# Two-layer graph network with layer and batch normalisation over 64 graphs

A Trainium2 kernel in raw Bass, and a series of changes to it. Each change is traced through the code, then its result is given.

The kernel runs five hand-written engine programs over 64 graphs of 128 nodes, two graphs per loop trip, with buffers chosen by the graph's parity `par`. In each graph TensorE fills the `d_bank` banks with 48 units of differences, ScalarE and VectorE turn even and odd units into indicators in two rings of four, and TensorE contracts these into `s_bank`. GpSimd splits values into parts, forms `hm` from the copied sums for every graph but the last, and applies the layer norm whose statistics VectorE computes. A tail then forms batch statistics and works through eight groups of eight graphs: a projection in `x_bank`, a product with `at_all` in `a_bank`, a residual, a second norm and the store of `x_all`. Counting semaphores order the engines against each other, with thresholds computed from the graph or group number.

## The inputs

The reference program's inputs, by name, type and shape:

~~~text
x: float32 [64, 128, 64]
adj: float32 [64, 128, 128]
L0_gnn_W1: float32 [128, 192]
L0_gnn_b1: float32 [192]
L0_gnn_W2: float32 [192, 64]
L0_gnn_b2: float32 [64]
L1_gnn_gamma: float32 [64]
L1_gnn_beta: float32 [64]
L1_gnn_W: float32 [64, 64]
L1_gnn_b: float32 [64]
~~~

## The kernel

This version passes the check below. Parts that the changes do not touch are left out, as marked.

~~~python
import concourse.bass as bass
from concourse import mybir
from contextlib import ExitStack
def gnn_kernel(nc, x, adj, W1, b1, W2, b2, gamma, beta, W, bvec, out):
    f32, bf16 = mybir.dt.float32, mybir.dt.bfloat16
    ALU, ACT, AX = mybir.AluOpType, mybir.ActivationFunctionType, mybir.AxisListType
    NB, N, F = x.shape
    H = W1.shape[1]
    EPS = 1e-5
    HU = 4
    UNITS = H // HU
    SETS = 8
    C1, HQ = 3, 2
    HH = H // 2
    HALF_UNITS = UNITS // 2
    PARTS = 3
    PROWS, QROWS = PARTS, PARTS * HU
    QP0 = PROWS * SETS
    BANKS = 4
    LAG = 4
    RING = 4
    BIG = float(2 ** 60)
    PAIRS = NB // 2
    EU = UNITS // 2
    WLOADS, QSTORES = SETS, C1
    assert UNITS == SETS * C1 * HQ and N == 128 and 2 * F == 128
    ctx = ExitStack()
    with ctx:
        def sb(name, shape, dt=f32):
            return ctx.enter_context(nc.sbuf_tensor(name, shape, dt))
        def sem(name):
            return ctx.enter_context(nc.semaphore(name))
        GB = 8
        GROUPS = NB // GB
# ... lines 35 to 103 left out
        d_bank = [ctx.enter_context(nc.psum_tensor(f"d_bank{i}", [128, 512], f32)) for i in range(BANKS)]
        s_bank = [ctx.enter_context(nc.psum_tensor(f"s_bank{i}", [128, 512], f32)) for i in range(2)]
        bx = ctx.enter_context(nc.psum_tensor("bx", [128, 512], f32))
        by = ctx.enter_context(nc.psum_tensor("by", [128, 512], f32))
        x_bank = [d_bank[0], d_bank[1], s_bank[0], s_bank[1]]
        a_bank = [d_bank[2], d_bank[3], bx, by]
        q_dram = [nc.dram_tensor(f"q_scratch{i}", (SETS, HU, PARTS, C1, HQ * N), f32, kind="Internal").ap()
                  for i in range(2)]
        p_dram = [nc.dram_tensor(f"p_scratch{i}", (PARTS, HH, HQ * N), f32, kind="Internal").ap()
# ... lines 113 to 131 left out
        hmt_psum, hmt_copied, l0_psum, l0_added = (sem(n) for n in ("hmt_psum", "hmt_copied", "l0_psum", "l0_added"))
        ln_step, x1_ready, x1_kept = sem("ln_step"), sem("x1_ready"), sem("x1_kept")
        x1t_psum, x1t_copied = sem("x1t_psum"), sem("x1t_copied")
        t_step, q_step, pow_consts = sem("t_step"), sem("q_step"), sem("pow_consts")
        var_ready, rstd_step, rstd_ready = sem("var_ready"), sem("rstd_step"), sem("rstd_ready")
        bn_var, bn_rstd = sem("bn_var"), sem("bn_rstd")
        stats_made, bn_ready, bn_comb, wbn_ready, e_psum = sem("stats_made"), sem("bn_ready"), sem("bn_comb"), sem("wbn_ready"), sem("e_psum")
        shift_ready, e_ready = sem("shift_ready"), sem("e_ready")
        rs_ready, less_ready, at_scaled = sem("rs_ready"), sem("less_ready"), sem("at_scaled")
        nmask_made, ones_made, centred = sem("nmask_made"), sem("ones_made"), sem("centred")
        nsd_made = sem("nsd_made")
        xw_psum, xe_ready, ax_psum = sem("xw_psum"), sem("xe_ready"), sem("ax_psum")
        zz_ready, zl_ready = sem("zz_ready"), sem("zl_ready")
        y2_ready, g_mv_ready = sem("y2_ready"), sem("g_mv_ready")
        g_step, g_ready, yf_ready = sem("g_step"), sem("g_ready"), sem("yf_ready")
        out_stored = sem("out_stored")
        block = ctx.enter_context(nc.Block())
        def hi(ap):
            return ap.bitcast(bf16)
        def graphs(eng, program):
            program(0, 0, True, False)
            program(1, 1, False, False)
            with eng.Fori(1, PAIRS - 1) as pair:
                program(2 * pair, 0, False, False)
                program(2 * pair + 1, 1, False, False)
            program(NB - 2, 0, False, False, True)
            program(NB - 1, 1, False, True, True)
        @block.sync
        def _(sp):
            sp.dma_start(x_in[:, :, :], x[0:2].rearrange("b j f -> j b f")).then_inc(x_loaded, 16)
            w1_v = W1.rearrange("(t f) h -> f t h", t=2)
# ... lines 163 to 169 left out
            def value(v):
                if isinstance(v, int):
                    return v
                reg = sp.alloc_register()
                sp.reg_mov(reg, v)
                return sp.snap(reg, donate=True)
            def counts(n):
                return {"parts": value(n + 1), "wq_before": value(16 * WLOADS * (n - 1)),
                        "mv_before": value(16 * (n - 1)), "d_before": value(EU * (n - 1)),
                        "q_stored": value(16 * QSTORES * (n + 1)), "p_stored": value(16 * (n + 1))}
# ... lines 180 to 202 left out
            operands(counts(0), 0, True)
            def graph(b, par, first, last, last_pair=False):
                ahead, done, pairs_done = value(b + 2), value(b + 1), value(b // 2 + 1)
                cnt = counts(b + 1)
                if not last_pair:
                    sp.wait_ge(at_psum, done)
                    sp.wait_ge(d_done, done)
                    sp.dma_start(a_in[par][:, :], adj[bass.ds(ahead, 1)].rearrange("a j k -> (a j) k"))\
                        .then_inc(a_loaded[par], 16)
                if par == 0 and not last_pair:
                    sp.wait_ge(xt_psum, pairs_done)
                    sp.dma_start(x_in[:, :, :], x[bass.ds(ahead, 2)].rearrange("b j f -> j b f"))\
                        .then_inc(x_loaded, 16)
                if not last:
                    operands(cnt, 1 - par, first)
                if first:
                    sp.dma_start(x_all[:, :, :], x.rearrange("b j f -> j b f")).then_inc(x_all_in, 16)
                    for i in range(2):
                        rows = slice(F * i, F * i + F)
                        sp.dma_start(lw[rows], W).then_inc(l1_in, 16)
                        sp.dma_start(gb[rows, 0:1], gamma.rearrange("(c a) -> c a", a=1)).then_inc(l1_in, 16)
                        sp.dma_start(gb[rows, 1:2], beta.rearrange("(c a) -> c a", a=1)).then_inc(l1_in, 16)
                    sp.dma_start(lb_row[:, :], bvec.rearrange("(a h) -> a h", a=1)).then_inc(l1_in, 16)
            graphs(sp, graph)
            for g in range(GROUPS):
                sp.wait_ge(yf_ready, g + 1)
                sp.dma_start(out[GB * g:GB * g + GB].rearrange("b j o -> j b o"), x_all[:, GB * g:GB * g + GB])\
                    .then_inc(out_stored, 16)
            sp.wait_ge(out_stored, 16 * GROUPS)
        @block.gpsimd
        def _(pool):
            steps = [0]
            def link(ins):
                steps[0] += 1
                ins.then_inc(pool_step, 1)
                pool.wait_ge(pool_step, steps[0])
            link(nc.gpsimd.memset(ident[:, :], 0.0))
            nc.gpsimd.affine_select(out=ident[:, :], in_=ident[:, :], compare_op=ALU.not_equal, fill=1.0,
                                    base=0, pattern=[[-1, 128]], channel_multiplier=1).then_inc(ident_ready, 1)
            link(nc.gpsimd.memset(pat_w[:, :], 0.0))
            for i in range(PROWS):
                link(nc.gpsimd.affine_select(out=pat_w[:, :], in_=pat_w[:, :], compare_op=ALU.not_equal, fill=1.0,
                                             base=-SETS * i, pattern=[[-1, SETS]], channel_multiplier=1))
            rows = SETS * PARTS
            link(nc.gpsimd.memset(pat_m[:, :], 1.0))
            link(nc.gpsimd.affine_select(out=pat_m[:, :], in_=pat_m[:, :], compare_op=ALU.is_ge, fill=0.0,
                                         base=-QP0, pattern=[[-rows, HU]], channel_multiplier=1))
            nc.gpsimd.affine_select(out=pat_m[:, :], in_=pat_m[:, :], compare_op=ALU.is_ge, fill=0.0,
                                    base=QP0 + rows - 1, pattern=[[rows, HU]], channel_multiplier=-1)\
                .then_inc(pats_ready, 1)
            nc.gpsimd.memset(ones_n[:, :], 1.0).then_inc(ones_made, 1)
            for i in range(2):
                nc.gpsimd.memset(qn[i][:, PARTS], 1.0).then_inc(qn_ones, 1)
            nc.gpsimd.memset(eps[:, :], EPS).then_inc(pow_consts, 1)
            nc.gpsimd.memset(half_down[:, :], -0.5).then_inc(pow_consts, 1)
            def split_t(n, par):
                for t in (1, 0):
                    pool.wait_ge(t_copied, 2 * n + 2 - t)
                    for i in range(1, PARTS):
                        part = tparts[par][:, i, t].rearrange("p q k -> p (q k)")
                        before = tparts[par][:, i - 1, t].rearrange("p q k -> p (q k)")
                        if i == 2:
                            pool.wait_ge(t_step, 2 * n + (1 if t else 2))
                        nc.gpsimd.tensor_tensor(part, before, hi(before)[:, 1::2], ALU.subtract)\
                            .then_inc(t_step if i == 1 else tq_split if t else tp_split, 1)
            def split_q(n, par):
                pool.wait_ge(pq_copied, n + 1)
                nc.gpsimd.tensor_tensor(pn[par][:, :], pn[par][:, :], b1_all[:, :], ALU.add).then_inc(q_step, 1)
                for i in range(1, PARTS):
                    t = qn[par]
                    if i == 2:
                        pool.wait_ge(q_step, 2 * n + 2)
                    nc.gpsimd.tensor_tensor(t[:, i], t[:, i - 1], hi(t[:, i - 1])[:, 1::2], ALU.subtract)\
                        .then_inc(q_step if i == 1 else q_split, 1)
            def degree_power(n, par):
                pool.wait_ge(d_done, n + 1)
                nc.gpsimd.tensor_tensor(rs_now[par][:, :], d_now[par][:, :], half_down[:, 0:1], ALU.pow)\
                    .then_inc(rs_ready, 1)
            def subtract_identity(n):
                pool.wait_ge(at_copied, n + 1)
                if not (isinstance(n, int) and n == 0):
                    pool.wait_ge(at_scaled, n)
                nc.gpsimd.tensor_tensor(at_less[:, :], at_raw[:, :], ident[:, :], ALU.subtract)\
                    .then_inc(less_ready, 1)
            def complement(n, par):
                pool.wait_ge(masks_made, n + 1)
                nc.gpsimd.tensor_tensor(nmask[par][:, :], ones_n[:, :], mask[par][:, :], ALU.subtract)\
                    .then_inc(nmask_made, 1)
            def finish_hm(o, par, first):
                pool.wait_ge(s_copied, 2 * o + 2)
                if not first:
                    pool.wait_ge(hmt_psum, o)
                nc.gpsimd.tensor_tensor(hm[:, :, :], pn[par][:, :].rearrange("p (t h) -> p t h", t=2),
                                        sums[par][:, :, PARTS], ALU.mult).then_inc(hm_step, 1)
                for i in range(PARTS):
                    pool.wait_ge(hm_step, PARTS * o + i + 1)
                    nc.gpsimd.tensor_tensor(hm[:, :, :], hm[:, :, :], sums[par][:, :, i], ALU.subtract)\
                        .then_inc(hm_ready if i == PARTS - 1 else hm_step, 1)
            def apply_norm(o, par):
                nc.gpsimd.tensor_tensor(x1[:, par], x1[:, par], ln_mv[:, 0:1].broadcast_to([128, F]), ALU.subtract)\
                    .then_inc(centred, 1)
                pool.wait_ge(centred, o + 1)
                pool.wait_ge(rstd_ready, o + 1)
                nc.gpsimd.tensor_tensor(x1[:, par], x1[:, par], ln_rstd[:, 0:1].broadcast_to([128, F]), ALU.mult)\
                    .then_inc(x1_ready, 1)
            def rstd(o):
                pool.wait_ge(var_ready, o + 1)
                nc.gpsimd.tensor_tensor(ln_var[:, :], ln_mv[:, 1:2], eps[:, 0:1], ALU.add).then_inc(rstd_step, 1)
                pool.wait_ge(rstd_step, o + 1)
                nc.gpsimd.tensor_tensor(ln_rstd[:, :], ln_var[:, :], half_down[:, 0:1], ALU.pow)\
                    .then_inc(rstd_ready, 1)
            split_t(0, 0)
            pool.wait_ge(pow_consts, 2)
            degree_power(0, 0)
            pool.wait_ge(ones_made, 1)
            complement(0, 0)
            subtract_identity(0)
            pool.wait_ge(bias_ready, 1)
            split_q(0, 0)
            def graph(b, par, first, last, last_pair=False):
                if not last:
                    split_t(b + 1, 1 - par)
                    degree_power(b + 1, 1 - par)
                if not first:
                    finish_hm(b - 1, 1 - par, isinstance(b, int) and b == 1)
                if not last:
                    subtract_identity(b + 1)
                if not first:
                    rstd(b - 1)
                    apply_norm(b - 1, 1 - par)
                if not last:
                    complement(b + 1, 1 - par)
                    split_q(b + 1, 1 - par)
                if par == 0 and not first:
                    keep_x1(b)
            def keep_x1(b):
                pool.wait_ge(x1_ready, b)
                pool_copy = nc.gpsimd.tensor_copy(x_all[:, bass.ds(b - 2, 2)], x1[:, :, :])
                pool_copy.then_inc(x1_kept, 1)
            graphs(pool, graph)
            rstd(NB - 1)
            apply_norm(NB - 1, 1)
            keep_x1(NB)
            pool.wait_ge(bn_var, 1)
            nc.gpsimd.tensor_tensor(bn[:, 4:5], bn[:, 3:4], half_down[:, 0:1], ALU.pow).then_inc(bn_rstd, 1)
            def add_x(g):
                pool.wait_ge(zl_ready, g + 1)
                if g == 0:
                    pool.wait_ge(x1_kept, PAIRS)
                nc.gpsimd.tensor_tensor(x_all[:, GB * g:GB * g + GB], zz[g], x_all[:, GB * g:GB * g + GB], ALU.add)\
                    .then_inc(y2_ready, 1)
            def scale_shift(g):
                i = g % 2
                pool.wait_ge(g_mv_ready, g + 1)
                if g >= 2:
                    pool.wait_ge(yf_ready, g - 1)
                nc.gpsimd.tensor_tensor(g_scale[i][:, :], g_mv[i][:, :, 1], half_down[:, 0:GB], ALU.pow)\
                    .then_inc(g_step, 1)
                pool.wait_ge(g_step, g + 1)
                nc.gpsimd.tensor_tensor(g_shift[i][:, :], g_mv[i][:, :, 0], g_scale[i][:, :], ALU.mult)\
                    .then_inc(g_ready, 1)
            for g in range(GROUPS + 1):
                if g < GROUPS:
# ... lines 366 to 369 left out
        def _(act):
            def fill_mv(i):
                nc.scalar.activation(mv[i][:, :, :, :, :].rearrange("p h c q k -> p h (c q k)"),
                                     pat_m[:, :].unsqueeze(2).broadcast_to([128, HU, C1 * HQ * N]), ACT.Copy)\
                    .then_inc(mv_init[i], 1)
            def fill_wq(i, c):
                nc.scalar.activation(wq[i][:, c].rearrange("p s q k -> p s (q k)"),
                                     pat_w[:, :].unsqueeze(2).broadcast_to([128, SETS, HQ * N]), ACT.Copy)\
                    .then_inc(wq_init[i], 1)
            def copy_xt(pair):
                act.wait_ge(xt_psum, pair + 1)
                nc.scalar.activation(xt[:, :], by[:, 0:N], ACT.Copy).then_inc(xt_copied, 1)
            def copy_t_q(n, par, first_use):
                act.wait_ge(t_psum, n + 1)
                if not first_use:
                    act.wait_ge(q_stored, 16 * QSTORES * (n - 1))
                    act.wait_ge(p_stored, 16 * (n - 1))
                nc.scalar.activation(tparts[par][:, 0, 1].rearrange("p q k -> p (q k)"),
                                     bx[0:HH, HQ * N:2 * HQ * N], ACT.Copy).then_inc(t_copied, 1)
            def copy_t_p(par):
                for q in range(HQ):
                    ins = nc.scalar.activation(tparts[par][:, 0, 0, q], bx[0:HH, N * q:N * q + N], ACT.Identity,
                                               bias=b1t_all[:, q:q + 1])
                ins.then_inc(t_copied, 1)
            def copy_at(n, first_use):
                act.wait_ge(at_psum, n + 1)
                if not first_use:
                    act.wait_ge(masks_made, n)
                    act.wait_ge(less_ready, n)
                nc.scalar.activation(at_raw[:, :], by[:, 0:N], ACT.Copy).then_inc(at_copied, 1)
            def scale_at(n, par):
                act.wait_ge(less_ready, n + 1)
                act.wait_ge(rs_ready, n + 1)
                nc.scalar.activation(at_all[:, bass.ds(n, 1)].rearrange("p a k -> p (a k)"), at_less[:, :],
                                     ACT.Identity, scale=rs_now[par][:, 0:1]).then_inc(at_scaled, 1)
            def copy_pq(n, par, first_use):
                act.wait_ge(pq_psum, n + 1)
                if not first_use:
                    act.wait_ge(contracted, UNITS * (n - 1))
                    act.wait_ge(hm_ready, n - 1)
                nc.scalar.activation(pn[par][:, :], bx[:, 0:H], ACT.Copy)
                nc.scalar.activation(qn[par][:, 0], bx[:, H:2 * H], ACT.Copy).then_inc(pq_copied, 1)
            def copy_sums(b, par, half, first_use):
                act.wait_ge(contracted, UNITS * b + HALF_UNITS * (half + 1))
                if not first_use and half == 0:
                    act.wait_ge(hm_ready, b - 1)
                nc.scalar.activation(sums[par][:, half].rearrange("p i h -> p (i h)"),
                                     s_bank[half][:, 0:(PARTS + 1) * HH], ACT.Copy).then_inc(s_copied, 1)
            def copy_hmt(o, first_use):
                act.wait_ge(hmt_psum, o + 1)
                if not first_use:
                    act.wait_ge(l0_psum, o)
                nc.scalar.activation(hm_t[:, :, :].rearrange("p t k -> p (t k)"), by[0:HH, 0:2 * N], ACT.Copy)\
                    .then_inc(hmt_copied, 1)
            def copy_x1t(pair):
                act.wait_ge(x1t_psum, pair + 1)
                nc.scalar.activation(x1t_all[:, bass.ds(pair, 1)].rearrange("p a k -> p (a k)"), by[:, 0:N], ACT.Copy)\
                    .then_inc(x1t_copied, 1)
# ... lines 428 to 439 left out
            nc.scalar.preload_act_table(ACT.Sigmoid)
            def graph(b, par, first, last, last_pair=False):
                for v in range(EU):
                    act.wait_ge(d_for_act, EU * b + v + 1)
                    if not (first and v < RING):
                        act.wait_ge(contracted, UNITS * b + 2 * (v - RING) + 1)
                    nc.scalar.activation(ind_a[v % RING][:, :], d_bank[2 * v % BANKS][:, :], ACT.Sigmoid, scale=BIG)\
                        .then_inc(act_ind, 1)
                    if v == 0 and not last:
                        copy_t_q(b + 1, 1 - par, first)
                    if v == 1 and not last:
                        copy_t_p(1 - par)
                    if v == 4 and not first:
                        copy_sums(b - 1, 1 - par, 1, True)
                    if v == 6 and not last:
                        copy_at(b + 1, False)
                    if v == 9 and first:
                        scale_at(0, 0)
                    if v == 21 and not last:
                        scale_at(b + 1, 1 - par)
                    if v == 11 and not first:
                        copy_hmt(b - 1, isinstance(b, int) and b == 1)
                    if v == 14:
                        copy_sums(b, par, 0, isinstance(b, int) and b < 2)
                    if v == 17 and not last:
                        copy_pq(b + 1, 1 - par, first)
                    if v == 19 and par == 0 and not last_pair:
                        copy_xt(b // 2 + 1)
                    if v == 23 and par == 0 and not first:
                        copy_x1t(b // 2 - 1)
            graphs(act, graph)
            copy_sums(NB - 1, 1, 1, True)
            copy_hmt(NB - 1, False)
            copy_x1t(PAIRS - 1)
            def copy_xe(g):
                act.wait_ge(xw_psum, g + 1)
                nc.scalar.activation(xe[g].rearrange("p b f -> p (b f)"), x_bank[g % 4][:, :], ACT.Copy)\
                    .then_inc(xe_ready, 1)
            def normalise(g):
                act.wait_ge(g_ready, g + 1)
                for k in range(GB):
                    y = x_all[:, GB * g + k]
                    ins = nc.scalar.activation(y, y, ACT.Identity, bias=g_shift[g % 2][:, k:k + 1],
                                               scale=g_scale[g % 2][:, k:k + 1])
                ins.then_inc(yf_ready, 1)
            AHEAD = 5
            for g in range(AHEAD):
                copy_xe(g)
            for g in range(GROUPS):
                if g + AHEAD < GROUPS:
                    copy_xe(g + AHEAD)
                normalise(g)
        @block.vector
        def _(dve):
            steps = [0]
            def link(ins):
                steps[0] += 1
                ins.then_inc(dve_step, 1)
                dve.wait_ge(dve_step, steps[0])
            nc.vector.memset(ones[:, :], 1.0)
            nc.vector.memset(ones_bf[:, :], 1.0)
            for i in range(2):
                nc.vector.memset(w_nat[i][:, :, :], 0.0)
                nc.vector.memset(w_t[i][:, :, :, :], 0.0)
            link(nc.vector.memset(w_bn[:, :, :], 0.0))
            dve.wait_ge(ident_ready, 1)
            nc.vector.tensor_scalar(neg_big[:, :], ident[:, :], -BIG, None, ALU.mult)
# ... lines 507 to 512 left out
            def even_units(ap, a, b):
                return ap.rearrange("p (v k h) -> p v k h", k=2, h=HU)[:, a:b, 0]
# ... lines 515 to 518 left out
            link(ins)
            def reorder(dst, src):
                for q in range(HQ):
                    ins = nc.vector.tensor_copy(
                        dst[:, q].rearrange("p (m c) -> p c m", c=C1),
                        src.rearrange("p (c q m) -> p c q m", c=C1, q=HQ)[:, :, q])
                return ins
            def weights(i):
                rows = slice(F * i, F * i + F)
                for t in range(2):
                    ins = reorder(w_t[i][rows, t], w_diff[rows, t])
                ins.then_inc(w_t_ready, 1)
                nc.vector.tensor_copy(w_nat[i][rows, 0], w_sign[rows, 0])
                nc.vector.tensor_copy(w_nat[i][rows, 1], w_raw[rows, 1]).then_inc(weights_ready, 1)
            def fill_wq(i, c):
                dve.wait_ge(pats_ready, 1)
                nc.vector.tensor_copy(wq[i][:, c].rearrange("p s q k -> p s (q k)"),
                                      pat_w[:, :].unsqueeze(2).broadcast_to([128, SETS, HQ * N]))\
                    .then_inc(wq_init[i], 1)
# ... lines 538 to 548 left out
            def degree(n, par):
                dve.wait_ge(a_loaded[par], 16 * (n // 2 + 1))
                nc.vector.tensor_reduce(d_now[par][:, :], a_in[par][:, :], AX.X, ALU.add).then_inc(d_done, 1)
            def make_masks(n, par):
                dve.wait_ge(at_copied, n + 1)
                at = at_raw[:, :]
                nc.vector.tensor_scalar(mask[par][:, :], at, 0.0, None, ALU.is_gt).then_inc(masks_made, 1)
            def negative_root(n, par):
                dve.wait_ge(rs_ready, n + 1)
                nc.vector.scalar_tensor_tensor(out=nsd_all[:, bass.ds(n, 1)], in0=d_now[par][:, :], scalar=-1.0,
                                               in1=rs_now[par][:, :], op0=ALU.mult, op1=ALU.mult)\
                    .then_inc(nsd_made, 1)
            def norm_step(o, par, k):
                xo = x_all[:, bass.ds(o, 1)].rearrange("p a f -> p (a f)")
                if k == 0:
                    dve.wait_ge(l0_psum, o + 1)
                    if isinstance(o, int) and o == 0:
                        dve.wait_ge(x_all_in, 16)
                    if par == 0 and not (isinstance(o, int) and o == 0):
                        dve.wait_ge(x1_kept, o // 2)
                        dve.wait_ge(x1t_psum, o // 2)
                    nc.vector.tensor_tensor(x1[:, par], xo, bx[:, 0:F], ALU.add).then_inc(l0_added, 1)
                elif k == 1:
                    dve.wait_ge(l0_added, o + 1)
                    nc.vector.bn_stats(ln_stats[:, :], x1[:, par]).then_inc(ln_step, 1)
                elif k == 2:
                    nc.vector.bn_aggr(ln_mv[:, :], ln_stats[:, :]).then_inc(var_ready, 1)
            degree(0, 0)
            make_masks(0, 0)
            weights(1)
            negative_root(0, 0)
            for c in range(C1 - 1):
                fill_wq(1, c)
            def graph(b, par, first, last, last_pair=False):
                for w in range(EU):
                    if w == 16 and not first:
                        if not (isinstance(b, int) and b == 1):
                            dve.wait_ge(x1_ready, b - 1)
                        dve.wait_ge(ln_step, b)
                    dve.wait_ge(d_for_dve, EU * b + w + 1)
                    if not (first and w < RING):
                        dve.wait_ge(contracted, UNITS * b + 2 * (w - RING) + 2)
                    nc.vector.scalar_tensor_tensor(
                        out=ind_v[w % RING][:, :].rearrange("p (h k) -> p h k", k=N),
                        in0=d_bank[(2 * w + 1) % BANKS][:, :].rearrange("p (h k) -> p h k", k=N), scalar=0.0,
                        in1=mask[par][:, :].unsqueeze(1).broadcast_to([128, HU, N]),
                        op0=ALU.is_gt, op1=ALU.mult).then_inc(dve_ind, 1)
                    if w == 0 and not last:
                        degree(b + 1, 1 - par)
                    if w in (14, 15, 16) and not first:
                        norm_step(b - 1, 1 - par, w - 14)
                    if w == 17 and not last:
                        make_masks(b + 1, 1 - par)
                    if w == 11 and not last:
                        negative_root(b + 1, 1 - par)
                    if last_pair and w % 6 == 5 and (w // 6 < 3 or last):
                        chunk_stats(4 * par + w // 6 - par)
            def chunk_stats(i):
                w = PAIRS * N // 8
                dve.wait_ge(x1t_copied, (i + 1) * PAIRS // 8)
                nc.vector.bn_stats(bn_st[:, i], x1t_all[:, :, :].rearrange("p a k -> p (a k)")[:, w * i:w * i + w])\
                    .then_inc(stats_made, 1)
            graphs(dve, graph)
            link(nc.vector.memset(havg[:, :], 0.0))
            link(nc.vector.memset(hdif[:, :], 0.0))
            for i in range(2):
                for j in range(2):
                    r, c = slice(F * i, F * i + F), slice(F * j, F * j + F)
                    src = ident[r, r]
                    link(nc.vector.tensor_scalar(havg[r, c], src, 0.5, None, ALU.mult))
                    link(nc.vector.tensor_scalar(hdif[r, c], src, -0.5 if i else 0.5, None, ALU.mult))
            dve.wait_ge(s_copied, 2 * NB)
            dve.wait_ge(hmt_psum, NB - 1)
            dve.wait_ge(hm_ready, NB - 1)
            link(nc.vector.tensor_tensor(hm[:, :, :], pn[1][:, :].rearrange("p (t h) -> p t h", t=2),
                                         sums[1][:, :, PARTS], ALU.mult))
            for i in range(PARTS):
                ins = nc.vector.tensor_tensor(hm[:, :, :], hm[:, :, :], sums[1][:, :, i], ALU.subtract)
                if i < PARTS - 1:
                    link(ins)
            ins.then_inc(hm_ready, 1)
            for k in range(3):
                if k == 2:
                    dve.wait_ge(x1_ready, NB - 1)
                    dve.wait_ge(ln_step, NB)
                norm_step(NB - 1, 1, k)
            chunk_stats(7)
            dve.wait_ge(stats_made, 8)
            nc.vector.bn_aggr(bn_mv[:, :], bn_st[:, :, :].rearrange("p a b -> p (a b)")).then_inc(bn_ready, 1)
            dve.wait_ge(bn_comb, 1)
            link(nc.vector.tensor_copy(bn[:, 0:3], bx[:, 0:3]))
            link(nc.vector.tensor_tensor(bn[:, 3:4], bn[:, 2:3], bn[:, 2:3], ALU.mult))
            nc.vector.tensor_scalar(bn[:, 3:4], bn[:, 3:4], bn[:, 1:2], EPS, ALU.add, ALU.add).then_inc(bn_var, 1)
            dve.wait_ge(bn_rstd, 1)
            dve.wait_ge(l1_in, 112)
# ... lines 644 to 663 left out
            def grouped(bank):
                return bank[:, :].rearrange("p (b f) -> p b f", f=F)
            def scale_ax(g):
                dve.wait_ge(ax_psum, g + 1)
                if g == 0:
                    dve.wait_ge(nsd_made, NB)
                nc.vector.tensor_tensor(zz[g], grouped(a_bank[g % 4]),
                                        nsd_all[:, GB * g:GB * g + GB].unsqueeze(2).broadcast_to([128, GB, F]),
                                        ALU.mult).then_inc(zz_ready, 1)
            def leaky(g):
                dve.wait_ge(zz_ready, g + 1)
                nc.vector.scalar_tensor_tensor(out=zz[g], in0=zz[g], scalar=0.01, in1=zz[g],
                                               op0=ALU.mult, op1=ALU.max).then_inc(zl_ready, 1)
            def stats(g):
                i = g % 2
                dve.wait_ge(y2_ready, g + 1)
                for k in range(GB):
                    ins = nc.vector.bn_stats(g_st[i][:, k], x_all[:, GB * g + k])
                link(ins)
                if g >= 2:
                    dve.wait_ge(g_ready, g - 1)
                for k in range(GB):
                    ins = nc.vector.bn_aggr(g_mv[i][:, k], g_st[i][:, k])
                link(ins)
                nc.vector.tensor_scalar(g_mv[i][:, :, 0], g_mv[i][:, :, 0], -1.0, None, ALU.mult)
                nc.vector.tensor_scalar(g_mv[i][:, :, 1], g_mv[i][:, :, 1], EPS, None, ALU.add).then_inc(g_mv_ready, 1)
            for g in range(GROUPS + 1):
                if g < GROUPS:
                    scale_ax(g)
                    leaky(g)
                if g >= 1:
                    stats(g - 1)
        @block.tensor
        def _(pe):
            def transpose_xt(pair):
                pe.wait_ge(x_loaded, 16 * (pair + 1))
                nc.tensor.transpose(by[:, 0:N], x_in[:, :, :].rearrange("p b f -> p (b f)"), ident[:, :])\
                    .then_inc(xt_psum, 1)
            def transpose_at(n, par):
                pe.wait_ge(a_loaded[par], 16 * (n // 2 + 1))
                nc.tensor.transpose(by[:, 0:N], a_in[par][:, :], ident[:, :]).then_inc(at_psum, 1)
            def project_t(n, par):
                for t in range(2):
                    for q in range(HQ):
                        k = (HQ * t + q) * N
                        ins = nc.tensor.matmul(bx[0:HH, k:k + N], w_t[par][:, t, q], xt[:, :], start=True, stop=True)
                ins.then_inc(t_psum, 1)
            def project_pq(n, par):
                nc.tensor.matmul(bx[:, 0:2 * H], xt[:, :], w_nat[par][:, :, :].rearrange("p t h -> p (t h)"),
                                 start=True, stop=True).then_inc(pq_psum, 1)
            def transpose_hm(o):
                pe.wait_ge(hm_ready, o + 1)
                for t in range(2):
                    ins = nc.tensor.transpose(by[0:HH, N * t:N * t + N], hm[:, t], ident[:, :])
                ins.then_inc(hmt_psum, 1)
            def layer0(o, par):
                pe.wait_ge(hmt_copied, o + 1)
                for t in range(2):
                    nc.tensor.matmul(bx[:, 0:F], hm_t[:, t], w2_sb[:, t], start=(t == 0), stop=False)
                for i in range(PARTS):
                    ins = nc.tensor.matmul(bx[:, 0:F], mask[par][:, :], hi(b2_parts[:, i])[:, 1::2],
                                           start=False, stop=(i == PARTS - 1))
                ins.then_inc(l0_psum, 1)
            def transpose_x1(pair):
                pe.wait_ge(x1_ready, 2 * pair + 2)
                nc.tensor.transpose(by[:, 0:N], x1[:, :, :].rearrange("p b f -> p (b f)"), ident[:, :])\
                    .then_inc(x1t_psum, 1)
            def contract(u, par):
                ring = ind_v if u % 2 else ind_a
                half, col = divmod(HU * u, HH)
                sums_out = s_bank[half][:, 0:(PARTS + 1) * HH].rearrange("p (i h) -> p i h", i=PARTS + 1)
                qv = hi(qn[par][:, :, :].rearrange("p i h -> p (i h)")).rearrange(
                    "p (i h e) -> p i h e", i=PARTS + 1, e=2)
                for h in range(HU):
                    ins = nc.tensor.matmul(sums_out[:, :, col + h],
                                           ring[(u // 2) % RING][:, N * h:N * h + N],
                                           qv[:, :, HU * u + h, 1], start=True, stop=True)
                ins.then_inc(contracted, 1)
            def difference(u, par):
# ... lines 743 to 752 left out
                nc.tensor.matmul(bank[:, :].rearrange("p (h k) -> p h k", k=N), wv, m, start=bool(u % 2), stop=True,
                                 skip_group_check=True)\
                    .then_inc(d_for_dve if u % 2 else d_for_act, 1)
            pe.wait_ge(ident_ready, 1)
            transpose_xt(0)
# ... lines 758 to 773 left out
            pe.wait_ge(bias_ready, 1)
            def graph(b, par, first, last, last_pair=False):
                for u in range(UNITS):
                    if u == 0 and not last:
# ... lines 778 to 825 left out
                    if not (first and u < BANKS):
                        pe.wait_ge(dve_ind if u % 2 else act_ind, EU * b + u // 2 - 1)
                    difference(u, par)
                    if u == LAG:
# ... lines 830 to 838 left out
            graphs(pe, graph)
            pe.wait_ge(act_ind, EU * NB)
            pe.wait_ge(dve_ind, EU * NB)
            for u in range(UNITS - LAG, UNITS):
                contract(u, 1)
            pe.wait_ge(hmt_copied, NB - 1)
            transpose_hm(NB - 1)
            pe.wait_ge(l0_added, NB - 1)
            layer0(NB - 1, 1)
            transpose_x1(PAIRS - 1)
            pe.wait_ge(bn_ready, 1)
            nc.tensor.matmul(bx[:, 0:2], havg[:, :], bn_mv[:, :], start=True, stop=True)
            nc.tensor.matmul(bx[:, 2:3], hdif[:, :], bn_mv[:, 0:1], start=True, stop=True).then_inc(bn_comb, 1)
            def project_x(g):
                if g >= 4:
                    pe.wait_ge(xe_ready, g - 3)
                for k in range(GB // 2):
                    nc.tensor.matmul(x_bank[g % 4][:, 2 * F * k:2 * F * k + 2 * F],
                                     x1t_all[:, GB // 2 * g + k], w_bn[:, :, :].rearrange("p a f -> p (a f)"),
                                     start=(k == 0), stop=False, skip_group_check=True)
            def add_e(g):
                nc.tensor.matmul(x_bank[g % 4][:, :].rearrange("p (b f) -> p b f", f=F), ones_bf[:, :],
                                 hi(e_sel[:, :])[:, 1::2].unsqueeze(1).broadcast_to([PARTS, GB, F]),
                                 start=False, stop=True, skip_group_check=True).then_inc(xw_psum, 1)
            pe.wait_ge(wbn_ready, 1)
            project_x(0)
            pe.wait_ge(shift_ready, 1)
            nc.tensor.matmul(by[0:PARTS, 0:F], shift[:, :], lw[0:F], start=True, stop=False)
            nc.tensor.matmul(by[0:PARTS, 0:F], ones[:, 0:PARTS], lb_row[:, :], start=False, stop=True)\
                .then_inc(e_psum, 1)
            project_x(1)
            pe.wait_ge(e_ready, 1)
            for g in range(2):
                add_e(g)
            for g in range(2, 4):
                project_x(g)
                add_e(g)
            for g in range(GROUPS):
                if g == 0:
                    pe.wait_ge(at_scaled, NB)
                pe.wait_ge(xe_ready, g + 1)
                if g >= 4:
                    pe.wait_ge(zz_ready, g - 3)
                for k in range(GB):
                    ins = nc.tensor.matmul(a_bank[g % 4][:, F * k:F * k + F], at_all[:, GB * g + k],
                                           xe[g][:, k], start=True, stop=True)
                ins.then_inc(ax_psum, 1)
                if g + 4 < GROUPS:
                    project_x(g + 4)
                    add_e(g + 4)
_INS = ["x", "adj", "L0_gnn_W1", "L0_gnn_b1", "L0_gnn_W2", "L0_gnn_b2",
        "L1_gnn_gamma", "L1_gnn_beta", "L1_gnn_W", "L1_gnn_b"]
_OUTS = [((64, 128, 64), "float32")]
def kernel(**inputs):
    import numpy as _np
    import concourse.bacc as _bacc
    from concourse import mybir as _mybir
    from concourse.bass_utils import run_bass_kernel_spmd as _run
    nc = _bacc.Bacc("TRN2", target_bir_lowering=False, num_devices=1)
    arrays, args = {}, []
    for name in _INS:
        a = _np.ascontiguousarray(inputs[name])
        arrays[f"in_{name}_dram"] = a
        args.append(nc.dram_tensor(f"in_{name}_dram", a.shape, _mybir.dt.from_np(a.dtype), kind="ExternalInput").ap())
    for i, (shape, dtype) in enumerate(_OUTS):
        dt = _mybir.dt.from_np(_np.dtype(dtype))
        args.append(nc.dram_tensor(f"out_{i}_dram", shape, dt, kind="ExternalOutput").ap())
# ... lines 906 to 909 left out
~~~

## The check

Each version is built for the chip and then run in the instruction-level simulator with its race detector on. The run must end, and the outputs must be finite and agree with the reference within bounds. A version can fail by a data race (a PSUM bank conflict among them), a semaphore race, a deadlock, NaN or inf, wrong values, a read of memory that it has not written, or a refusal by the build. The simulator fills memory that was never written with NaN and refuses most reads of bytes that still belong to an earlier tile.

## Change 1, to the kernel above

~~~diff
--- before.py
+++ after.py
@@ -144,6 +144,7 @@
         zz_ready, zl_ready = sem("zz_ready"), sem("zl_ready")
         y2_ready, g_mv_ready = sem("y2_ready"), sem("g_mv_ready")
         g_step, g_ready, yf_ready = sem("g_step"), sem("g_ready"), sem("yf_ready")
+        last_ready = sem("last_ready")
         out_stored = sem("out_stored")
         block = ctx.enter_context(nc.Block())
         def hi(ap):
@@ -226,6 +227,8 @@
             graphs(sp, graph)
             for g in range(GROUPS):
                 sp.wait_ge(yf_ready, g + 1)
+                if g == GROUPS - 1:
+                    sp.wait_ge(last_ready, 1)
                 sp.dma_start(out[GB * g:GB * g + GB].rearrange("b j o -> j b o"), x_all[:, GB * g:GB * g + GB])\
                     .then_inc(out_stored, 16)
             sp.wait_ge(out_stored, 16 * GROUPS)
@@ -477,7 +480,8 @@
                     .then_inc(xe_ready, 1)
             def normalise(g):
                 act.wait_ge(g_ready, g + 1)
-                for k in range(GB):
+                last = g == GROUPS - 1
+                for k in range(0, GB, 2 if last else 1):
                     y = x_all[:, GB * g + k]
                     ins = nc.scalar.activation(y, y, ACT.Identity, bias=g_shift[g % 2][:, k:k + 1],
                                                scale=g_scale[g % 2][:, k:k + 1])
@@ -609,14 +613,15 @@
                 nc.vector.bn_stats(bn_st[:, i], x1t_all[:, :, :].rearrange("p a k -> p (a k)")[:, w * i:w * i + w])\
                     .then_inc(stats_made, 1)
             graphs(dve, graph)
-            link(nc.vector.memset(havg[:, :], 0.0))
+            nc.vector.memset(havg[:, :], 0.0)
             link(nc.vector.memset(hdif[:, :], 0.0))
             for i in range(2):
                 for j in range(2):
                     r, c = slice(F * i, F * i + F), slice(F * j, F * j + F)
                     src = ident[r, r]
-                    link(nc.vector.tensor_scalar(havg[r, c], src, 0.5, None, ALU.mult))
-                    link(nc.vector.tensor_scalar(hdif[r, c], src, -0.5 if i else 0.5, None, ALU.mult))
+                    nc.vector.tensor_scalar(havg[r, c], src, 0.5, None, ALU.mult)
+                    ins = nc.vector.tensor_scalar(hdif[r, c], src, -0.5 if i else 0.5, None, ALU.mult)
+            link(ins)
             dve.wait_ge(s_copied, 2 * NB)
             dve.wait_ge(hmt_psum, NB - 1)
             dve.wait_ge(hm_ready, NB - 1)
@@ -693,6 +698,13 @@
                     leaky(g)
                 if g >= 1:
                     stats(g - 1)
+            dve.wait_ge(g_ready, GROUPS)
+            i = (GROUPS - 1) % 2
+            for k in range(1, GB, 2):
+                y = x_all[:, GB * (GROUPS - 1) + k]
+                ins = nc.vector.tensor_scalar(y, y, g_scale[i][:, k:k + 1], g_shift[i][:, k:k + 1],
+                                              ALU.mult, ALU.add)
+            ins.then_inc(last_ready, 1)
         @block.tensor
         def _(pe):
             def transpose_xt(pair):
@@ -870,12 +882,10 @@
             pe.wait_ge(e_ready, 1)
             for g in range(2):
                 add_e(g)
-            for g in range(2, 4):
-                project_x(g)
-                add_e(g)
+            project_x(2)
+            add_e(2)
+            pe.wait_ge(at_scaled, NB)
             for g in range(GROUPS):
-                if g == 0:
-                    pe.wait_ge(at_scaled, NB)
                 pe.wait_ge(xe_ready, g + 1)
                 if g >= 4:
                     pe.wait_ge(zz_ready, g - 3)
@@ -883,9 +893,9 @@
                     ins = nc.tensor.matmul(a_bank[g % 4][:, F * k:F * k + F], at_all[:, GB * g + k],
                                            xe[g][:, k], start=True, stop=True)
                 ins.then_inc(ax_psum, 1)
-                if g + 4 < GROUPS:
-                    project_x(g + 4)
-                    add_e(g + 4)
+                if g + 3 < GROUPS:
+                    project_x(g + 3)
+                    add_e(g + 3)
 _INS = ["x", "adj", "L0_gnn_W1", "L0_gnn_b1", "L0_gnn_W2", "L0_gnn_b2",
         "L1_gnn_gamma", "L1_gnn_beta", "L1_gnn_W", "L1_gnn_b"]
 _OUTS = [((64, 128, 64), "float32")]
~~~

The last group's normalisation is shared between ScalarE and VectorE with a new semaphore `last_ready`, several `link` calls around `havg` and `hdif` go, and `project_x` and `add_e` run three groups ahead. Two things are to be checked: whether the writes of `havg` and `hdif` stay ordered up to their matmuls, and whether the last store of `x_all` starts only after both engines' writes have landed.

`link` makes VectorE wait for its instruction. The `havg` memset stands just ahead of the linked `hdif` memset, and the VectorE queue is strict FIFO (the Trainium skill, "PSUM — Partial Sum Buffer"), so both zero fills precede the loop. Its eight `tensor_scalar` instructions write eight disjoint 64x64 blocks and read only `ident`; they need no order among themselves. `link(ins)` waits for the eighth, and `bn_ready`, awaited before both matmuls, is raised further down that queue.

In group 7 ScalarE writes k = 0, 2, 4, 6 and brings `yf_ready` to 8; VectorE writes k = 1, 3, 5, 7 and brings `last_ready` to 1. Both start only at `g_ready` 8, when scale and shift are complete. SP waits for both counts before the last store.

From trip 1 on, `project_x(g + 3)` reuses the bank of group `g - 1`, and trip `g` has already passed `xe_ready` at `g + 1`. `copy_xe(7)` needs `add_e(7)` of trip 4, which needs `xe_ready` 5 and `zz_ready` 1, met by `copy_xe(4)` and `scale_ax(0)`.

Verdict: it passes the check.

Result: the version passed the check.

## Change 2, on top of change 1

~~~diff
--- before.py
+++ after.py
@@ -704,7 +704,7 @@
                 y = x_all[:, GB * (GROUPS - 1) + k]
                 ins = nc.vector.tensor_scalar(y, y, g_scale[i][:, k:k + 1], g_shift[i][:, k:k + 1],
                                               ALU.mult, ALU.add)
-            ins.then_inc(last_ready, 1)
+            ins.then_inc(yf_ready, 1)
         @block.tensor
         def _(pe):
             def transpose_xt(pair):
~~~

The final VectorE `tensor_scalar` on the last group of `x_all` now increments `yf_ready` where it incremented `last_ready`. Two things are to be checked: whether each threshold on `yf_ready` still implies that the group it stands for is complete, and whether `sp.wait_ge(last_ready, 1)` is met by some increment.

ScalarE's `normalise(g)` raises `yf_ready` once per group, so 8 increments come from groups 0 to 7. VectorE now adds a ninth after `dve.wait_ge(g_ready, GROUPS)`. Count 8 of `g_ready` comes from `scale_shift(7)`, which waits for `yf_ready` at 6, so thresholds up to 6 are met by ScalarE alone. Beyond that, VectorE's increment and the one of `normalise(6)` have no order between them: `normalise(6)` needs `g_ready` 7 and runs eight activations on another queue. SP's wait at `g == 6` asks for 7. The seventh increment can be that of `normalise(6)`, or VectorE's while group 6 is still being written. The count no longer names one producer, which is a semaphore race, and on a chip the store could read unfinished columns.

The line `.then_inc(last_ready, 1)` became an added increment of `yf_ready`, so `sp.wait_ge(last_ready, 1)` has lost its source and would park SP before the last store. That wait belongs to `g == 7`, behind the ambiguous wait of `g == 6`, so the race is met first.

Verdict: it fails with a semaphore race.

Result: the version failed with a semaphore race.

~~~text
SemaphoreRace: SP (I-306) waits for semaphore $189 yf_ready >= 7, which can be met by Activation (I-1606) (incremented it to 7) and also by Activation (I-1606) (incremented it to 7), Activation (I-1611) (incremented it to 9): on hardware the wait may pass after either.
~~~

## Change 3, on top of change 1

~~~diff
--- before.py
+++ after.py
@@ -882,10 +882,12 @@
             pe.wait_ge(e_ready, 1)
             for g in range(2):
                 add_e(g)
-            project_x(2)
-            add_e(2)
-            pe.wait_ge(at_scaled, NB)
+            for g in range(2, 4):
+                project_x(g)
+                add_e(g)
             for g in range(GROUPS):
+                if g == 0:
+                    pe.wait_ge(at_scaled, NB)
                 pe.wait_ge(xe_ready, g + 1)
                 if g >= 4:
                     pe.wait_ge(zz_ready, g - 3)
@@ -893,9 +895,9 @@
                     ins = nc.tensor.matmul(a_bank[g % 4][:, F * k:F * k + F], at_all[:, GB * g + k],
                                            xe[g][:, k], start=True, stop=True)
                 ins.then_inc(ax_psum, 1)
-                if g + 3 < GROUPS:
-                    project_x(g + 3)
-                    add_e(g + 3)
+                if g + 4 < GROUPS:
+                    project_x(g + 4)
+                    add_e(g + 4)
 _INS = ["x", "adj", "L0_gnn_W1", "L0_gnn_b1", "L0_gnn_W2", "L0_gnn_b2",
         "L1_gnn_gamma", "L1_gnn_beta", "L1_gnn_W", "L1_gnn_b"]
 _OUTS = [((64, 128, 64), "float32")]
~~~

TensorE again runs `project_x` and `add_e` four groups ahead of the `at_all` matmuls, with four groups issued before the loop and the `at_scaled` wait moved inside it at `g == 0`. Two things are to be checked: whether `copy_xe` has read each `x_bank` before `project_x` overwrites it, and whether the waits among `xe_ready`, `xw_psum` and `zz_ready` can all be met in this order.

Groups 0 to 3 take the four `x_bank` entries once each before the loop. In trip `g`, `project_x(g + 4)` returns to bank `g % 4`, which `copy_xe(g)` reads. `project_x` waits for `xe_ready` at `(g + 4) - 3`, that is `g + 1`, the count `copy_xe(g)` raises on completion. The bank is therefore read before its first new matmul.

The four `add_e` calls before the loop bring `xw_psum` to 4, so `copy_xe(0)` to `copy_xe(3)` can run. Trips 0 to 3 issue `add_e(4)` to `add_e(7)`; they need `xe_ready` 1 to 4 and no `zz_ready`, so `xw_psum` reaches 8 without any `scale_ax`. The `at_scaled` wait asks for 64: `scale_at(0)` and 63 calls at `v == 21`, all ahead of `copy_xe` on ScalarE's queue. Trips 4 to 7 need `zz_ready` 1 to 4, raised by `scale_ax(0)` to `scale_ax(3)` on `ax_psum` 1 to 4 of earlier trips. `copy_xe(5)` precedes `normalise(0)`; `copy_xe(6)` and `copy_xe(7)` stand behind `normalise(0)` and `normalise(1)`, whose statistics follow `scale_ax(1)` and `scale_ax(2)`, so of the `ax_psum` counts they need 2 and 3. Every wait points to an earlier trip or to the code before the loop.

Verdict: it passes the check.

Result: the version passed the check.
